# A change to a kernel

A Trainium2 kernel in raw Bass. Each change is traced through the code before it is run; then its result is given, and at the end why.

## The inputs

From the reference program:

~~~python
kernel_name = 'mk_xattn_seq_d1_seqx_r2_9019f8'
~~~

The reference program's inputs, by name, type and shape:

~~~text
x: float32 [8, 1024, 1024]
ctx_2048: float32 [8, 64, 1024]
mask_BxS2_bf1: bool [8, 64]
L0_xattn_Wq: float32 [1024, 1024]
L0_xattn_Wk: float32 [1024, 1024]
L0_xattn_Wv: float32 [1024, 1024]
L0_xattn_Wo: float32 [1024, 1024]
L0_xattn_ln_gamma: float32 [1024]
L0_xattn_ln_beta: float32 [1024]
L0_xattn_gate: float32 [1]
~~~

## The kernel

This version passes the check below. Parts that the changes do not touch are left out, as marked.

~~~python
from contextlib import ExitStack
import concourse.bass as bass
from concourse import mybir
ALU = mybir.AluOpType
ACT = mybir.ActivationFunctionType
AX = mybir.AxisListType
F32 = mybir.dt.float32
F32R = mybir.dt.float32r
U8 = mybir.dt.uint8
P = 128
EPS = 1e-5
HEAD = 64
BIG = 2.0 ** 100
KIB = 1024
def xattn_kernel(nc, x, x_t, ctx_x, mask, wq_b, wk_t, wv_t, wo_t, gamma, beta, gate, out):
    rows, D = x.shape
    B, S = mask.shape
    T = rows // B
    NC = D // P
    CT = B * S // P
    HC = NC // 2
    HD = D // 2
    HT = 512
    assert T == 1024 and D == 1024 and B == 8 and S == 64
    ROUNDS = 2 * B
    STEPS = 14 * ROUNDS
    P1, P5, P6, P3, P7, P2, P4 = range(7)
    QW = 256
    PROBS = 7
    TURNED = 3
    BY_KEY = 4
# ... lines 32 to 38 stand in the diff
    with ExitStack() as ctx:
        ARENA = 218
        arena = ctx.enter_context(nc.sbuf_tensor("arena", [P, ARENA * KIB], U8))
        origin = nc.sbuf_base - ARENA * KIB
        def at(name, kib, shape, dt=F32):
            return nc.alloc_sbuf_tensor_at(name, shape, dt, offset=origin + kib * KIB)
        def sb(name, shape, dt=F32):
            return ctx.enter_context(nc.sbuf_tensor(name, shape, dt))
        def sem(name):
            return ctx.enter_context(nc.semaphore(name))
        def sems(name, n):
            return [sem(f"{name}{i}") for i in range(n)]
        banks = ctx.enter_context(nc.psum_tensor("banks", [P, 8, 512], F32))
        parts = at("parts", 0, [P, 7, 2, HC, HD], F32R)
        b_raw = at("b_raw", 112, [P, 3, HC, HD])
        xq = at("xq", 136, [P, 3, HC, HT])
        a_sum = at("a_sum", 160, [P, 2, HC, 2, P])
        a_ring = at("a_ring", 168, [P, 2, 2, HC, 2, P], F32R)
# ... lines 57 to 62 stand in the diff
        p_by_key = at("p_by_key", 130, [P, BY_KEY - 1, HT])
        wo_quarter = at("wo_quarter", 200, [P, 2, 4, QW])
        wo_sum = at("wo_sum", 208, [P, 4, QW])
        wo_ring = at("wo_ring", 212, [P, 3, 2, QW], F32R)
# ... lines 67 to 73 stand in the diff
        m_stage = [at("m_stage0", 184, [P, B, HD]), at("m_stage1", 152, [P, B, HD]), at("m_stage2", 168, [P, B, HD])]
        ident = sb("ident", [P, P])
        mask_f = sb("mask_f", [P, B, S])
        p_by_key0 = nc.alloc_sbuf_tensor_at("p_by_key0", [P, HT], F32, offset=nc.sbuf_base - B * S * 4)
        mask_u8 = sb("mask_u8", [P, B, S], U8)
        gamma_s = sb("gamma_s", [P, NC])
        beta_s = sb("beta_s", [P, NC])
        gate_s = sb("gate_s", [P, 1])
        tanh_gate = sb("tanh_gate", [P, 1])
        stats = sb("stats", [P, CT, 2, 6])
        mean_var = sb("mean_var", [P, CT, 2])
        neg_half = sb("neg_half", [P, 1])
        var_eps = sb("var_eps", [P, CT])
        neg_mean = sb("neg_mean", [P, CT])
        rstd = sb("rstd", [P, CT])
        some_key = sb("some_key", [P, B])
        key_rec = sb("key_rec", [P, B])
        v_scale = sb("v_scale", [P, CT])
# ... lines 92 to 101 left out
        ctx_in = sems("ctx_in", CT)
# ... lines 103 to 117 left out
        k_done = sem("k_done")
        k_hi_made = sem("k_hi_made")
        k_lo_made = sem("k_lo_made")
        wo_quarter_in = sems("wo_quarter_in", 2)
        wo_summed = sem("wo_summed")
        wo_hi_made = sem("wo_hi_made")
        wo_lo_made = sem("wo_lo_made")
        wo_split_stored = sems("wo_split_stored", 3)
        m_done = sem("m_done")
        m_copied_a = sem("m_copied_a")
        m_copied_b = sem("m_copied_b")
# ... lines 129 to 136 stand in the diff
        sum_made = sem("sum_made")
        a_hi_made = sem("a_hi_made")
        a_lo_made = sem("a_lo_made")
        b_hi_made = sem("b_hi_made")
        b_lo_made = sem("b_lo_made")
        t_made = sem("t_made")
        mask_made = sem("mask_made")
        item_done = sem("item_done")
        copied = sem("copied")
        added = sem("added")
        q_in = sems("q_in", 4)
        q_stored = sems("q_stored", 4)
# ... lines 149 to 154 stand in the diff
        sum_done = sem("sum_done")
        rec_done = sem("rec_done")
        probs_done = sem("probs_done")
        p_transposed = sem("p_transposed")
        turned = sem("turned")
        p_stored = sems("p_stored", TURNED)
        p_in = sems("p_in", BY_KEY)
        p_hi_made = sem("p_hi_made")
        p_lo_made = sem("p_lo_made")
        o_done = sem("o_done")
# ... lines 165 to 168 left out
        others = [("K", 1, c) for c in range(2, NC)] + [("V", half, c) for half in range(2) for c in range(NC)]
        TURNS = [[("K", 0, c)] for c in range(NC)] + [[("K", 1, 0)], [("K", 1, 1)]]
        for i in range(2 * NC):
            TURNS.append([("M", i // NC, i % NC), others.pop(0)])
# ... lines 173 to 175 left out
        OPS = [op for turn in TURNS for op in turn]
        ITEMS = len(OPS)
        GROUPS = 2 * NC
        LEAD = 4
        def wait_item_used(eng, w):
            kind, half, c = OPS[w]
            if kind == "M":
                eng.wait_ge(m_done, 4 * (NC * half + c + 1))
            elif c == NC - 1:
                eng.wait_ge(k_done if kind == "K" else v_done, HC * (half + 1))
            else:
                eng.wait_ge(kv_used, (14 if kind == "V" else 0) + 7 * half + c + 1)
        def raw_item(w):
            return w_raw[w // 8 % 2][:, w % 8, :]
        def weight_item(w):
            kind, half, c = OPS[w]
            src = {"K": wk_t, "M": wq_b, "V": wv_t}[kind]
            return src[c * P:(c + 1) * P, half * HD:(half + 1) * HD]
# ... lines 194 to 198 left out
        ON_F = (P5, P3, P2)
# ... lines 200 to 208 left out
        def sum_operands(n, k):
            if k == P5:
                return a_quad(n, 1, 0), a_quad(n, 1, 1), ALU.add
            if k == P6:
                return a_sum[:, 0], a_quad(n, 0, 0), ALU.subtract
            if k == P3:
                return a_quad(n, 0, 1), a_sum[:, 1], ALU.subtract
            return a_quad(n, 0, 0), a_quad(n, 1, 0), ALU.subtract
        def wait_quad(eng, n, half):
# ... lines 218 to 220 left out
            else:
                eng.wait_ge(o_made, NC * (n - ROUNDS) + HC * (half + 1))
# ... lines 223 to 231 left out
        def wait_b(eng, rnd, slot):
            if rnd > 0:
                eng.wait_ge(b_in[slot], (32 if slot == 2 else 16) * rnd)
            elif slot == 2:
                for i in range(HC):
                    eng.wait_ge(b22_in[i], 16)
            else:
                for i in range(NC * slot, NC * slot + HC):
# ... lines 240 to 244 left out
        def refills(s):
            return [(rnd, q) for rnd in range(B) for q in range(14) if refill_step(rnd, q) == s]
# ... lines 247 to 261 left out
        def quad_rows(ap, n, q):
            base = n % ROUNDS * HT
            rr, nh = q // 2, q % 2
            return ap[base:base + HT, :].rearrange("(g r i) d -> i r g d", g=2, r=2)[:, rr, :, nh * HD:(nh + 1) * HD]
        UNITS = 8 * ROUNDS
        MAX, EXP, SUM, TURN, FETCH = 0, 2, 4, 6, 9
        AHEAD_PE, AHEAD = 9, 12
        def values_at(u):
            return 56 * (ROUNDS + u // 8 - 1) + 7 * (u % 8) - 9
        def split_slot(u):
            return (values_at(u) - 9) // 4
        def evac_slot(u):
            return (values_at(u) + 2) // 4
        SOFT = []
        for u in range(UNITS):
            SOFT.append(split_slot(u) - (AHEAD_PE if u < ON_PE else AHEAD))
            if u > 0:
# ... lines 279 to 284 stand in the diff
            return probs[:, u % PROBS, :]
        def by_key(u):
            if u < ON_PE:
                return banks[:, 6, :]
            i = (u - ON_PE) % BY_KEY
            return p_by_key[:, i - 1, :] if i else p_by_key0[:]
        def o_bank(u):
            return banks[:, 7 if u < ON_PE or u % 2 else 6, :]
        def wait_by_key(eng, u):
            if u < ON_PE:
# ... lines 295 to 299 left out
        def _(sp):
# ... lines 301 to 303 left out
            def load_wo_quarter(i):
# ... lines 305 to 309 left out
                for quad in range(4):
                    rows_ = HD * (quad // 2) + c * P
                    cols = HD * (quad % 2) + h * QW
                    sp.dma_start(wo_quarter[:, i % 2, quad, :], wo_t[rows_:rows_ + P, cols:cols + QW]
                                 ).then_inc(wo_quarter_in[i % 2], 16)
            def load_x(y):
                n, half = y // 2, y % 2
                b, blk = n // 2, n % 2
                src = x_t[b * D + half * HD:b * D + (half + 1) * HD, blk * HT:(blk + 1) * HT]
                sp.dma_start(xq[:, y % 3], src.rearrange("(c p) t -> p c t", p=P)).then_inc(x_in[y % 3], 16)
            def load_b(slot, rnd, half, nh):
                src = m_scr[rnd, half * HD:(half + 1) * HD, nh * HD:(nh + 1) * HD]
                sp.dma_start(b_raw[:, slot], src.rearrange("(c p) n -> p c n", p=P)).then_inc(b_in[slot], 16)
            def store_m(i):
                half, c = i // NC, i % NC
                rows_, cols = slice(c * P, (c + 1) * P), slice(half * HD, (half + 1) * HD)
                sp.wait_ge(m_copied_a, 4 * i + 4)
                sp.wait_ge(m_copied_b, 4 * i + 4)
                first = m_stage[i % 3][:, 0, :]
                if half == 0 and c >= HC:
                    sp.dma_start(m_scr[0, rows_, cols], first).then_inc(m_stored[i % 3], 16)
                elif c < HC:
                    sp.dma_start(b_raw[:, half, c, :], first).then_inc(m_stored[i % 3], 16)
                else:
                    sp.dma_start(b_raw[:, 2, c - HC, :], first).then_inc(b22_in[c - HC], 16)
# ... lines 335 to 343 stand in the diff
            sp.dma_start(gamma_s[:], gamma).then_inc(consts_in, 16)
            sp.dma_start(beta_s[:], beta).then_inc(consts_in, 16)
            for w in range(16):
                load_weight(w)
            sp.dma_start(gate_s[:], gate.partition_broadcast(P)).then_inc(gate_in, 16)
            sp.dma_start(mask_u8[:], mask.partition_broadcast(P)).then_inc(mask_in, 16)
            ahead = 16
            for t in range(ITEMS):
                kind, half, c = OPS[t]
                if kind == "M":
                    store_m(NC * half + c)
# ... lines 355 to 357 left out
                if kind == "K" and half == 0 and c in (5, 7):
                    load_x((c - 5) // 2)
                if (kind, half, c) == ("V", 1, 0):
# ... lines 361 to 365 left out
            def load_s(u):
# ... lines 367 to 370 left out
                elif u >= PROBS + ON_PE:
                    sp.wait_ge(turned, u - PROBS - ON_PE + 1)
                elif u >= PROBS:
# ... lines 374 to 377 left out
                src = s_scr[base:base + HT, j * P:(j + 1) * P].rearrange("(t i) n -> i t n", i=P)
                sp.dma_start(prob(u).rearrange("p (t n) -> p t n", t=4), src).then_inc(s_in[u % PROBS], 16)
            def store_p(u):
                v = u - ON_PE
                sp.wait_ge(turned, v + 1)
                to = p_scr[v].rearrange("(h k) i n -> k h i n", h=4)
                for i in range(4):
                    sp.dma_start(to[:, :, i, :], p_turned[v % TURNED][i * Q32:(i + 1) * Q32, :].rearrange(
                        "k (h n) -> k h n", h=4)).then_inc(p_stored[v % TURNED], 16)
            def fetch_p(u):
                v = u - ON_PE
                if v == 0:
                    sp.wait_ge(mask_made, ROUNDS)
                elif v == 1:
                    sp.wait_ge(b_lo_made, 14 * B)
                elif v >= BY_KEY:
                    sp.wait_ge(p_lo_made, u - BY_KEY + 1)
                sp.wait_ge(p_stored[v % TURNED], 64 * (v // TURNED + 1))
                sp.dma_start(by_key(u), p_scr[v].rearrange("p i n -> p (i n)")).then_inc(p_in[v % BY_KEY], 16)
# ... lines 397 to 405 stand in the diff
                sp.wait_ge(q_stored[q], 16 * n)
                sp.dma_start(c_out[:, q], quad_rows(x, n, q)).then_inc(q_in[q], 16)
            def load_first_x():
                sp.dma_start(first_x[:], quad_rows(x, ROUNDS, 0)).then_inc(q_in[0], 16)
            def after_product(n, k):
                scores_round = n < ROUNDS
                done = 3 * n if scores_round else 3 * ROUNDS + 7 * (n - ROUNDS) + k + 1
                if k == P3:
                    sp.wait_ge(added, done + 1 if scores_round else done)
                    store_quad(n, 1)
# ... lines 416 to 427 left out
            def load_wo_part(k, c):
                if c == 0:
                    sp.wait_ge(item_done, 2 * (14 * (B - 1) + 7 + k + 1))
# ... lines 431 to 434 left out
            def slot(z):
                s, g = z // 2, z % 2
                n, k = s // 7, s % 7
                for u in units(soft_slot, z - FETCH):
# ... lines 439 to 442 left out
                if g == 0:
# ... lines 444 to 453 left out
                    for rnd, q in refills(s - 1):
                        if q == 7:
                            sp.wait_ge(b_lo_made, 14 * rnd + 8)
                            sp.wait_ge(t_made, 8 * rnd + 6)
                            if rnd == 0:
                                for i in range(HC, NC):
                                    sp.wait_ge(m_stored[i % 3], 32 * (i // 3 + 1))
                            load_b(2, rnd, 1, 0)
                        if rnd + 1 < B:
# ... lines 463 to 478 left out
                for u in units(soft_slot, z - TURN):
                    if ON_PE <= u < ON_PE + 4:
                        store_p(u)
                for u in units(soft_slot, z + 3):
# ... lines 483 to 492 left out
                if z == 2 * 99:
                    sp.wait_ge(v_zeroed, 1)
                    for i in range(2):
                        sp.wait_ge(v_stored[i], 16)
                    for four in range(2):
                        load_v(0, four)
                for u in units(evac_slot, z):
# ... lines 500 to 503 left out
                for u in units(soft_slot, z - TURN):
                    if u >= ON_PE + 4:
                        store_p(u)
            for z in range(2 * STEPS):
                slot(z)
                for i in range(28):
                    if 2 * (14 * (B - 1) + 8) + (18 * i // 28) == z:
# ... lines 511 to 518 left out
        def _(pool):
# ... lines 520 to 525 left out
            for i in range(CT):
# ... lines 527 to 530 left out
            for w in range(ITEMS):
                hi, lo = w_ring[:, w % 8, 0, :], w_ring[:, w % 8, 1, :]
                pool.wait_ge(w_hi_made, w + 1)
                nc.gpsimd.tensor_tensor(lo, raw_item(w), hi.bitcast(F32), ALU.subtract).then_inc(w_lo_made, 1)
            def sum_a(n, k):
# ... lines 536 to 540 left out
                elif k == P6:
                    pool.wait_ge(sum_made, 4 * n + 1)
                    pool.wait_ge(a_lo_made, 7 * (n - 1) + P7 + 1)
                elif k == P3:
# ... lines 545 to 550 left out
            def normalise(u):
                pr = prob(u).rearrange("p (g s) -> p g s", s=S)
                rec = row_rec[:, u % 2, :].unsqueeze(2).to_broadcast([P, 8, S])
                pool.wait_ge(rec_done, u + 1)
                nc.gpsimd.tensor_tensor(pr, pr, rec, ALU.mult).then_inc(probs_done, 1)
            def split_p_lo(u):
                pool.wait_ge(p_hi_made, u + 1)
                if u == ON_PE:
                    pool.wait_ge(p_lo_made, ON_PE)
                nc.gpsimd.tensor_tensor(p_parts[:, u % 2, 1, :], by_key(u), p_parts[:, u % 2, 0, :].bitcast(F32),
                                        ALU.subtract).then_inc(p_lo_made, 1)
            for s in range(90, STEPS):
                n, k = s // 7, s % 7
                if k == P5 and n >= ROUNDS:
                    sum_a(n, P3)
                if k == P6 and n >= ROUNDS:
# ... lines 567 to 573 stand in the diff
                            split_p_lo(u)
                    for u in units(soft_slot, z - SUM):
                        normalise(u)
                    if k == P4 and ROUNDS <= n + 1 < 2 * ROUNDS:
                        sum_a(n + 1, (P5, P6)[z % 2])
        @block.scalar
        def _(act):
            def split_weight_hi(w):
                act.wait_ge(w_in[w % 16], 16 * (w // 16 + 1))
                if w >= 8:
                    wait_item_used(act, w - 8)
                nc.scalar.copy(w_ring[:, w % 8, 0, :], raw_item(w)).then_inc(w_hi_made, 1)
            def normalise_context(i):
                act.wait_ge(neg_mean_made, i + 1)
                n = D if i < CT - 1 else HD
                nc.scalar.activation(ctx_n[:, i, 0:n], ctx_n[:, i, 0:n], ACT.Identity, bias=neg_mean[:, i:i + 1],
                                     scale=rstd[:, i:i + 1]).then_inc(normed if i < CT - 1 else last_normed, 1)
            def split_ctx_hi(c):
                act.wait_ge(a_scaled, c + 1)
                nc.scalar.copy(a_parts[:, 0, c, :], a_scaled_t[:, c, :]).then_inc(ctx_hi_made, 1)
            def copy_k_hi(half):
                for p in range(HC):
                    act.wait_ge(k_done, HC * half + p + 1)
                    nc.scalar.mul(k_half[half][:, 0, p, :], banks[:, HC * half + p, :], HEAD ** -0.5
                                  ).then_inc(k_hi_made, 1)
            def copy_m(i, p):
                act.wait_ge(m_done, 4 * i + p + 1)
                if p == 0:
                    wait(act, m_stored[i % 3], 32 * (i // 3) - (16 if i == 15 else 0))
                    if i == 15:
                        act.wait_ge(b22_in[0], 16)
# ... lines 605 to 618 stand in the diff
                split_weight_hi(w)
            for c in range(NC):
                split_ctx_hi(c)
                if c in (1, 3):
                    split_weight_hi(2 + c // 2)
            act.wait_ge(gate_in, 16)
            nc.scalar.activation(tanh_gate[:], gate_s[:], ACT.Tanh).then_inc(gate_ready, 1)
            def split_a_hi(s):
                n, k = s // 7, s % 7
                if k in A_QUAD:
                    wait_quad(act, n, A_QUAD[k][1])
# ... lines 630 to 635 left out
                nc.scalar.copy(a_ring[:, s % 2, 0], a_source(n, k)).then_inc(a_hi_made, 1)
            def split_b_hi(rnd, q):
                k, c = q // 2, 2 * (q % 2)
                if 0 < rnd < B:
                    act.wait_ge(item_done, 2 * (14 * (rnd - 1) + 7 + k + 1))
                elif rnd == 0 and q == 0:
                    act.wait_ge(w_lo_made, 40)
                elif rnd == 0 and q == 2:
                    act.wait_ge(m_done, 4 * GROUPS)
                elif rnd == 0 and q == 4:
                    act.wait_ge(v_stored[0], 16)
                elif rnd == 0 and q == 6:
                    for w in range(40, 44):
                        wait_item_used(act, w)
                elif rnd == 0 and q == 8:
                    act.wait_ge(v_done, 2 * CT)
                elif rnd == 0 and q == 12:
# ... lines 653 to 655 left out
                elif k == P3:
                    wait_b(act, rnd, 2)
                elif k == P2:
# ... lines 659 to 661 left out
                nc.scalar.copy(parts[:, k, 0, c:c + 2, :], b_raw[:, B_HOME[k], c:c + 2, :]).then_inc(b_hi_made, 1)
            def round_wo(w):
# ... lines 664 to 667 left out
                nc.scalar.copy(wo_ring[:, w % 3, 0, :], wo_source(w)).then_inc(wo_hi_made, 1)
# ... lines 669 to 673 left out
            def bank_pair(n, k):
                return banks[:, 4:6, :] if k in ON_F else banks[:, 2 * (n % 2):2 * (n % 2) + 2, :]
            def copy_out(n, k):
                if n < ROUNDS and k in FIRST_USE:
# ... lines 678 to 682 left out
                    nc.scalar.copy(c_out[:, TARGET[k]], bank_pair(n, k)).then_inc(copied, 1)
            def put_mask(n):
# ... lines 685 to 691 left out
                src = mask_f[:, n // 2:n // 2 + 1, :].to_broadcast([P, 2 * NC, S])
                to = banks[:, 2 * (n % 2):2 * (n % 2) + 2, :].rearrange("p g (h s) -> p (g h) s", s=S)
                nc.scalar.copy(to, src).then_inc(mask_made, 1)
            def exponential(u):
                act.wait_ge(max_done, u + 1)
                for g in range(8):
                    cols = slice(g * S, (g + 1) * S)
                    last = nc.scalar.activation(prob(u)[:, cols], prob(u)[:, cols], ACT.Exp,
                                                bias=neg_max[:, u % 2, g:g + 1])
                last.then_inc(exp_done, 1)
            def split_p_hi(u):
                wait_by_key(act, u)
                if u == 0:
# ... lines 705 to 710 stand in the diff
                act.wait_ge(o_done, u + 1)
                if j % HC == 0:
                    wait_pair_free(act, y)
                to, src = xq[:, y % 3, j % HC, :], o_bank(u)
                if u >= ON_PE:
                    to = to.rearrange("p (t i q) -> p i t q", t=4, i=4)
                    src = src.rearrange("p (i t q) -> p i t q", t=4, i=4)
                nc.scalar.copy(to, src).then_inc(o_made, 1)
            for t in range(ITEMS):
                kind, half, c = OPS[t]
                if t + LEAD < ITEMS:
                    split_weight_hi(t + LEAD)
                if kind == "M":
                    for p in range(4):
                        copy_m(NC * half + c, p)
                        if (half, c) == (1, 5) and p % 2 == 1:
                            split_b_hi(0, p // 2)
                elif c == NC - 1 and kind == "K":
# ... lines 729 to 735 stand in the diff
            put_mask(0)
# ... lines 737 to 743 stand in the diff
                for w in wo_pieces(s - 1):
                    store_wo_split(w)
                if s > 0:
                    copy_out((s - 1) // 7, (s - 1) % 7)
                if s % 7 == 1 and s // 7 + 1 < ROUNDS:
                    put_mask(s // 7 + 1)
                for rnd, q in refills(s):
                    split_b_hi(rnd, q)
                for w in wo_pieces(s):
                    round_wo(w)
                for z in (2 * s, 2 * s + 1):
                    for u in units(split_slot, z):
                        split_p_hi(u)
                    for u in units(evac_slot, z):
# ... lines 758 to 763 stand in the diff
                dve.wait_ge(ctx_in[i], 16)
                nc.vector.bn_stats(stats[:, i, h, :], ctx_n[:, i, h * 512:(h + 1) * 512]).then_inc(stats_made, 1)
            def take_neg_mean(i):
                dve.wait_ge(rstd_made, i + 1)
                nc.vector.scalar_tensor_tensor(out=neg_mean[:, i:i + 1], in0=mean_var[:, i, 0:1], scalar=-1.0,
                                               in1=rstd[:, i:i + 1], op0=ALU.mult, op1=ALU.mult
                                               ).then_inc(neg_mean_made, 1)
            for i in range(CT):
                take_stats(i, 0)
                take_stats(i, 1)
# ... lines 774 to 780 left out
            take_neg_mean(CT - 1)
            last = ctx_n[:, CT - 1, HD:D]
            nc.vector.tensor_scalar(last, last, mean_var[:, CT - 1, 0:1], rstd[:, CT - 1:CT],
                                    ALU.subtract, ALU.mult).then_inc(last_normed, 1)
            def scale_context(c):
                dve.wait_ge(a_transposed, c + 1)
                nc.vector.tensor_scalar(a_scaled_t[:, c, :], banks[:, c, :], gamma_s[:, c:c + 1], beta_s[:, c:c + 1],
                                        ALU.mult, ALU.add).then_inc(a_scaled, 1)
            def split_ctx_lo(c):
                dve.wait_ge(ctx_hi_made, c + 1)
                nc.vector.tensor_tensor(a_parts[:, 1, c, :], a_scaled_t[:, c, :], a_parts[:, 0, c, :].bitcast(F32),
                                        ALU.subtract).then_inc(ctx_lo_made, 1)
            dve.wait_ge(consts_in, 32)
            for c in range(NC):
# ... lines 795 to 797 left out
            for c in range(HC, NC):
                split_ctx_lo(c)
            dve.wait_ge(mask_in, 16)
            nc.vector.tensor_scalar(mask_f[:], mask_u8[:], -1.0, BIG, ALU.add, ALU.mult).then_inc(mask_step, 1)
# ... lines 802 to 804 left out
            nc.vector.tensor_scalar(some_key[:], some_key[:], BIG, 1.0 / BIG, ALU.add, ALU.mult).then_inc(mask_step, 1)
# ... lines 806 to 808 left out
            nc.vector.tensor_tensor(key_rec[:], key_rec[:], some_key[:], ALU.mult).then_inc(mask_step, 1)
# ... lines 810 to 812 left out
            for h in range(2):
                rr = slice(h * S, (h + 1) * S)
                nc.vector.tensor_scalar(v_scale[rr, :], by_parity[rr, :, h], tanh_gate[rr, 0:1], None, ALU.mult
                                        ).then_inc(mask_step, 1)
            def split_k_lo(half):
                for p in range(HC):
                    dve.wait_ge(k_hi_made, HC * half + p + 1)
                    nc.vector.scalar_tensor_tensor(out=k_half[half][:, 1, p, :], in0=banks[:, HC * half + p, :],
                                                   scalar=HEAD ** -0.5, in1=k_half[half][:, 0, p, :].bitcast(F32),
                                                   op0=ALU.mult, op1=ALU.subtract).then_inc(k_lo_made, 1)
            def copy_m(i, p):
                dve.wait_ge(m_done, 4 * i + p + 1)
                if p == 0:
                    wait(dve, m_stored[i % 3], 32 * (i // 3) - (16 if i == 15 else 0))
                    if i == 15:
                        dve.wait_ge(b22_in[0], 16)
# ... lines 829 to 840 stand in the diff
                nc.vector.tensor_tensor(a_ring[:, s % 2, 1], a_source(n, k), a_ring[:, s % 2, 0].bitcast(F32),
                                        ALU.subtract).then_inc(a_lo_made, 1)
            def split_b_lo(rnd, q):
                k, c = q // 2, 2 * (q % 2)
                dve.wait_ge(b_hi_made, 14 * rnd + q + 1)
                nc.vector.tensor_tensor(parts[:, k, 1, c:c + 2, :], b_raw[:, B_HOME[k], c:c + 2, :],
                                        parts[:, k, 0, c:c + 2, :].bitcast(F32), ALU.subtract).then_inc(b_lo_made, 1)
            def sum_b(rnd, k, h):
                r0, r1, r2 = (b_raw[:, i, 2 * h:2 * h + 2, :] for i in range(3))
                if k == P5:
                    wait_b(dve, rnd, 1)
                    dve.wait_ge(b_lo_made, 14 * rnd + h + 1)
                    to, one, two = r0, r1, r0
                elif k == P6:
                    wait_b(dve, rnd, 2)
                    dve.wait_ge(b_lo_made, 14 * rnd + 2 + h + 1)
                    to, one, two = r0, r2, r0
                elif k == P7:
                    dve.wait_ge(t_made, 8 * rnd + h + 1)
                    to, one, two = r1, r2, r1
                else:
                    dve.wait_ge(t_made, 8 * rnd + 2 + h + 1)
                    dve.wait_ge(b_lo_made, 14 * rnd + 10 + h + 1)
                    to, one, two = r2, r2, r0
                nc.vector.tensor_tensor(to, one, two, ALU.subtract).then_inc(t_made, 1)
            def sum_wo(w):
# ... lines 867 to 871 left out
                if k == P5:
                    to, one, two = t1, b12, b11
                elif k == P7:
                    to, one, two = t3, b22, b12
                elif k == P6:
                    dve.wait_ge(wo_summed, 4 * (w // 7) + 1)
                    to, one, two = t2, b22, t1
                else:
                    dve.wait_ge(wo_summed, 4 * (w // 7) + 3)
                    to, one, two = t4, b21, t2
                nc.vector.tensor_tensor(to, one, two, ALU.subtract).then_inc(wo_summed, 1)
            def split_wo_lo(w):
                dve.wait_ge(wo_hi_made, w + 1)
                nc.vector.tensor_tensor(wo_ring[:, w % 3, 1, :], wo_source(w), wo_ring[:, w % 3, 0, :].bitcast(F32),
                                        ALU.subtract).then_inc(wo_lo_made, 1)
            def sum_a(n, k):
# ... lines 888 to 895 left out
                elif k == P6:
# ... lines 897 to 899 left out
                elif k == P3:
# ... lines 901 to 911 left out
            def bank_pair(n, k):
                return banks[:, 4:6, :] if k in ON_F else banks[:, 2 * (n % 2):2 * (n % 2) + 2, :]
# ... lines 914 to 936 left out
            def row_max(u):
                dve.wait_ge(s_in[u % PROBS], 16 * (u // PROBS + 1))
                wait(dve, exp_done, u - 1)
                nc.vector.tensor_reduce(neg_max[:, u % 2, :], prob(u).rearrange("p (g s) -> p g s", s=S),
                                        AX.X, ALU.max, negate=True).then_inc(max_done, 1)
            def sum_rows(u):
                dve.wait_ge(exp_done, u + 1)
                nc.vector.reduce_sum(row_sum[:, u % 2, :], prob(u).rearrange("p (g s) -> p g s", s=S),
                                     AX.X).then_inc(sum_done, 1)
                dve.wait_ge(sum_done, u + 1)
                wait(dve, probs_done, u - 1)
                nc.vector.reciprocal(row_rec[:, u % 2, :], row_sum[:, u % 2, :]).then_inc(rec_done, 1)
            def turn_blocks(u):
                v = u - ON_PE
                dve.wait_ge(probs_done, u + 1)
                wait(dve, p_stored[v % TURNED], 64 * (v // TURNED))
                if v == TURNED - 1:
# ... lines 954 to 959 stand in the diff
                                        ALU.subtract).then_inc(p_lo_made, 1)
            for t in range(ITEMS):
                kind, half, c = OPS[t]
                if kind == "M":
                    for p in range(4):
                        copy_m(NC * half + c, p)
                        if (half, c) == (1, 5) and p % 2 == 1:
                            split_b_lo(0, p // 2)
                        if (half, c) == (1, 6) and p % 2 == 1:
# ... lines 969 to 977 stand in the diff
                sum_b(0, P6, h)
            split_a_lo(0)
# ... lines 980 to 996 stand in the diff
                    if s == 0:
                        for h in range(2):
                            sum_b(0, P7, h)
                    if k == P5:
                        sum_a(n, P3)
                    if k == P6:
                        sum_a(n, P7)
                    if k == P4 and n + 1 < ROUNDS:
                        sum_a(n + 1, P5)
                    if s > 0:
                        add_out((s - 1) // 7, (s - 1) % 7)
                refill(s)
                for w in wo_pieces(s):
                    split_wo_lo(w)
                for w in wo_pieces(s + 1):
                    if WO_ORDER[w % 7] in (P5, P7, P6, P4):
                        sum_wo(w)
# ... lines 1014 to 1027 stand in the diff
        def _(pe):
            pe.wait_ge(ident_made, 1)
            for i in range(CT):
                if i < CT - 1:
                    pe.wait_ge(normed, i + 1)
                else:
                    pe.wait_ge(last_normed, 2)
                for c in range(NC):
                    t = pe.transpose(banks[:, c, i * P:(i + 1) * P], ctx_n[:, i, c * P:(c + 1) * P], ident[:])
                    if i == CT - 1:
                        t.then_inc(a_transposed, 1)
            def three(to, w_parts, m_parts, first, last, joined=False):
                (wh, wl), (mh, ml) = w_parts, m_parts
                pe.matmul(to, wl, mh, start=first, stop=False, skip_group_check=joined)
                pe.matmul(to, wh, ml, start=False, stop=False, skip_group_check=joined)
                return pe.matmul(to, wh, mh, start=False, stop=last, skip_group_check=joined)
            def k_tile(w, p):
                _, half, c = OPS[w]
                cols = slice(p * P, (p + 1) * P)
                if c == 0:
                    pe.wait_ge(a_scaled, HC * half + p + 1)
                if half == 0 and p == 0:
                    pe.wait_ge(ctx_lo_made, c + 1)
                m = three(banks[:, HC * half + p, :], [w_ring[:, w % 8, t, cols] for t in range(2)],
                          [a_parts[:, t, c, :] for t in range(2)], c == 0, c == NC - 1)
                if c == NC - 1:
                    m.then_inc(k_done, 1)
                elif p == HC - 1:
                    m.then_inc(kv_used, 1)
            def m_pair(w, p):
                _, half, c = OPS[w]
                pair = 4 * (NC * half + c) + p
                if c == 0:
                    pe.wait_ge(k_lo_made, max(HC * half + p + 1, 2 * (p % 2) + 2))
                if pair >= 2:
                    pe.wait_ge(m_copied_a, pair - 1)
                    pe.wait_ge(m_copied_b, pair - 1)
                for t_w, t_k in ((1, 0), (0, 1), (0, 0)):
                    for h in range(2):
                        rr = slice(h * HEAD, (h + 1) * HEAD)
                        m = pe.matmul(banks[:, 2 * (p % 2) + h, :], w_ring[rr, w % 8, t_w, p * P:(p + 1) * P],
                                      k_half[half][rr, t_k, p, :], start=t_w == 1, stop=t_w == 0 and t_k == 0)
                m.then_inc(m_done, 1)
            def v_tile(w, i):
                _, half, c = OPS[w]
                if c == 0:
# ... lines 1074 to 1080 stand in the diff
                    m.then_inc(v_done, 1)
                elif i == CT - 1:
                    m.then_inc(kv_used, 1)
            first = 0
            for turn in TURNS:
                for quarter in range(4):
                    for w in range(first, first + len(turn)):
                        tile = {"K": k_tile, "M": m_pair, "V": v_tile}[OPS[w][0]]
                        if len(turn) == 1:
                            if quarter == 0:
                                pe.wait_ge(w_lo_made, w + 1)
                            tile(w, quarter)
                        elif quarter % 2 == 0:
# ... lines 1094 to 1096 left out
                            tile(w, quarter + 1)
                first += len(turn)
            def transpose_p(u):
                pe.wait_ge(probs_done, u + 1)
                wait(pe, p_lo_made, u)
                for t in range(4):
                    cols = slice(t * P, (t + 1) * P)
                    m = pe.transpose(banks[:, 6, cols], prob(u)[:, cols], ident[:])
                m.then_inc(p_transposed, 1)
            def values(u):
                m, j = u // 8, u % 8
# ... lines 1108 to 1114 stand in the diff
                n, k = s // 7, s % 7
                rnd = s // 14
                if g == 0:
                    pe.wait_ge(a_lo_made, s + 1)
                    if n % 2 == 0 and rnd < B:
                        pe.wait_ge(b_lo_made, 14 * rnd + 2 * k + 2)
                    if n == ROUNDS:
                        pe.wait_ge(wo_part_in[k], 64)
                    if s == 0:
# ... lines 1124 to 1130 stand in the diff
                        if k == P6:
                            pe.wait_ge(copied, 4 * n + 1)
                        if k == P3:
                            pe.wait_ge(copied, 4 * n + 2)
                        if k == P7:
                            pe.wait_ge(copied, 4 * n + 3)
                        if k == P2:
                            pe.wait_ge(added, 3 * n + 1)
                        if k == P4:
                            pe.wait_ge(added, 3 * n + 2)
                        if k == P5:
# ... lines 1142 to 1144 left out
                    else:
# ... lines 1146 to 1148 left out
                        elif k == P5:
# ... lines 1150 to 1154 left out
                to = banks[:, 4 + g, :] if k in ON_F else banks[:, 2 * (n % 2) + g, :]
                opens = k in ON_F[::2] or (k == P1 and n >= ROUNDS)
                for c in range(HC):
                    last = three(to, [a_ring[:, s % 2, t, c, g, :] for t in range(2)],
                                 [parts[:, k, t, c, :] for t in range(2)], opens and c == 0, c == HC - 1, True)
                    if c == HC - 1:
                        last.then_inc(item_done, 1)
                    for u in units(values_at, 4 * (2 * s + g) + c):
                        values(u)
                    for u in units(values_at, 4 * (2 * s + g) + c + 11):
# ... lines 1165 to 1168 left out
def kernel(x, ctx_2048, mask_BxS2_bf1, L0_xattn_Wq, L0_xattn_Wk, L0_xattn_Wv, L0_xattn_Wo,
# ... lines 1170 to 1192 left out
    args = [nc.dram_tensor(name, a.shape, mybir.dt.from_np(a.dtype), kind="ExternalInput").ap()
            for name, a in arrays.items()]
    out = nc.dram_tensor("out", (b * t, d), F32, kind="ExternalOutput").ap()
# ... lines 1196 to 1198 left out
~~~

## The check

Each version is built for the chip and then run in the instruction-level simulator with its race detector on. The run must end, and the outputs must be finite and agree with the reference within bounds. A version can fail by a data race, a semaphore race, a deadlock, NaN or inf, wrong values, a read of memory that it has not written, or a refusal by the build. The simulator fills memory that was never written with NaN and refuses most reads of bytes that still belong to an earlier tile.

## Change 1, to the kernel above

~~~diff
--- before.py
+++ after.py
@@ -32,7 +32,7 @@
     Q32 = 32
     m_scr = nc.dram_tensor("m_scratch", [B, D, D], F32, kind="Internal").ap()
     s_scr = nc.dram_tensor("s_scratch", [rows, D], F32, kind="Internal").ap()
-    v_scr = nc.dram_tensor("v_scratch", [B * S, NC, 2, P], F32, kind="Internal").ap()
+    v_scr = nc.dram_tensor("v_scratch", [B * S, D], F32, kind="Internal").ap()
     wo_scr = nc.dram_tensor("wo_split_scratch", [7, P, 2, HC, HD], F32, kind="Internal").ap()
     ON_PE = 16
     p_scr = nc.dram_tensor("p_scratch", [8 * ROUNDS - ON_PE, P, 4, P], F32, kind="Internal").ap()
@@ -57,6 +57,7 @@
         c_out = at("c_out", 184, [P, 4, 2, HD])
         p_parts = at("p_parts", 112, [P, 2, 2, HT], F32R)
         v_diag = at("v_diag", 120, [P, NC, 2, P], F32R)
+        v_raw = at("v_raw", 120, [P, NC, 2, P])
         probs = at("probs", 200, [P, PROBS, HT])
         p_turned = [at(f"p_turned{i}", kib, [P, HT]) for i, kib in enumerate((214, 216, 128))]
         first_x = at("first_x", 214, [P, 2, HD])
@@ -67,7 +68,7 @@
         w_raw = [at("w_raw0", 0, [P, 8, HD]), at("w_raw1", 200, [P, 8, HD])]
         k_half = [at(f"k_half{h}", 32 - 16 * h, [P, 2, HC, B * S], F32R) for h in range(2)]
         w_ring = at("w_ring", 48, [P, 8, 2, HD], F32R)
-        v_out = [at("v_out0", 32, [P, CT, HC, 2, P], F32R), at("v_out1", 96, [P, CT, HC, 2, P], F32R)]
+        v_out = [at("v_out0", 32, [P, CT, HD]), at("v_out1", 96, [P, CT, HD])]
         a_parts = at("a_parts", 80, [P, 2, NC, B * S], F32R)
         ctx_n = at("ctx_n", 184, [P, CT, D])
         a_scaled_t = at("a_scaled_t", 152, [P, NC, B * S])
@@ -129,8 +130,7 @@
         m_stored = sems("m_stored", 3)
         b22_in = sems("b22_in", 4)
         v_done = sem("v_done")
-        v_hi_made = sem("v_hi_made")
-        v_lo_made = sem("v_lo_made")
+        v_made = sem("v_made")
         v_stored = sems("v_stored", 2)
         x_in = sems("x_in", 3)
         b_in = sems("b_in", 3)
@@ -149,6 +149,8 @@
         wo_part_in = sems("wo_part_in", 7)
         v_zeroed = sem("v_zeroed")
         v_in = sems("v_in", 2)
+        v_hi_made = sem("v_hi_made")
+        v_lo_made = sem("v_lo_made")
         s_in = sems("s_in", PROBS)
         max_done = sem("max_done")
         exp_done = sem("exp_done")
@@ -279,6 +281,8 @@
                 SOFT[u] = max(SOFT[u], SOFT[u - 1] + 1)
         def soft_slot(u):
             return SOFT[u]
+        def v_split(z):
+            return [(b, four) for b in range(B) for four in range(2) if values_at(16 * b + 4 * four) // 4 - 3 == z]
         def units(when, now):
             return [u for u in range(UNITS) if when(u) == now]
         def prob(u):
@@ -335,9 +339,8 @@
                 sp.dma_start(m_scr[1:B, rows_, cols].rearrange("b p n -> p b n"), m_stage[i % 3][:, 1:B]
                              ).then_inc(m_stored[i % 3], 16)
             def store_v(half):
-                sp.wait_ge(v_lo_made, CT * (half + 1))
-                to = v_scr[:, HC * half:HC * (half + 1)].rearrange("(i p) g t e -> p i (g t e)", p=P)
-                sp.dma_start(to, v_out[half][:].rearrange("p i g t e -> p i (g t e)").bitcast(F32)
+                sp.wait_ge(v_made, CT * (half + 1))
+                sp.dma_start(v_scr[:, HD * half:HD * (half + 1)].rearrange("(i p) e -> p i e", p=P), v_out[half][:]
                              ).then_inc(v_stored[half], 16)
             for i in range(CT):
                 sp.dma_start(ctx_n[:, i, :], ctx_x[i * P:(i + 1) * P, :]).then_inc(ctx_in[i], 16)
@@ -397,9 +400,8 @@
             def load_v(b, four):
                 for h in range(2):
                     rr = slice(h * HEAD, (h + 1) * HEAD)
-                    src = v_scr[b * S:(b + 1) * S, 4 * four:4 * four + 4, :, rr].rearrange("s g t e -> s (g t) e")
-                    to = v_diag[rr, 4 * four:4 * four + 4, :, rr].rearrange("s g t e -> s (g t) e")
-                    sp.dma_start(to.bitcast(F32), src).then_inc(v_in[four], 16)
+                    src = v_scr[b * S:(b + 1) * S, HD * four:HD * (four + 1)].rearrange("s (g e) -> s g e", g=4)
+                    sp.dma_start(v_raw[rr, 4 * four:4 * four + 4, 1, rr], src[:, :, rr]).then_inc(v_in[four], 16)
             def store_quad(n, q):
                 sp.dma_start(quad_rows(s_scr if n < ROUNDS else out, n, q), c_out[:, q]).then_inc(q_stored[q], 16)
             def load_quad(n, q):
@@ -567,7 +569,7 @@
                     sum_a(n, P7)
                 if s == 98:
                     pool.wait_ge(b_lo_made, 14 * (B - 1) + 10)
-                    nc.gpsimd.memset(v_diag[:].bitcast(F32), 0.0).then_inc(v_zeroed, 1)
+                    nc.gpsimd.memset(v_raw[:], 0.0).then_inc(v_zeroed, 1)
                 for z in (2 * s, 2 * s + 1):
                     for u in units(split_slot, z):
                         if u >= ON_PE:
@@ -605,14 +607,14 @@
                 to = m_stage[i % 3][:, :, 2 * p * S:(2 * p + 1) * S]
                 nc.scalar.copy(to, banks[:, 2 * (p % 2), :].rearrange("p (b s) -> p b s", s=S)
                                ).then_inc(m_copied_a, 1)
-            def copy_v_hi(half, i):
+            def copy_v(half, i):
                 act.wait_ge(v_done, CT * half + i + 1)
                 if i == 0 and half == 0:
                     act.wait_ge(mask_step, 7)
                 if i == 0 and half == 1:
                     act.wait_ge(v_done, 2 * CT)
-                nc.scalar.activation(v_out[half][:, i, :, 0, :], banks[:, 4 + i, :].rearrange("p (g e) -> p g e", g=HC), ACT.Copy,
-                                     scale=v_scale[:, i:i + 1]).then_inc(v_hi_made, 1)
+                nc.scalar.activation(v_out[half][:, i, :], banks[:, 4 + i, :], ACT.Copy, scale=v_scale[:, i:i + 1]
+                                     ).then_inc(v_made, 1)
             for i in range(CT):
                 normalise_context(i)
             for w in range(2):
@@ -705,6 +707,10 @@
                     act.wait_ge(t_made, 8 * B)
                 wait(act, o_done, u - 1)
                 nc.scalar.copy(p_parts[:, u % 2, 0, :], by_key(u)).then_inc(p_hi_made, 1)
+            def split_v_hi(b, four):
+                act.wait_ge(v_in[four], 32 * (b + 1))
+                half = slice(4 * four, 4 * four + 4)
+                nc.scalar.copy(v_diag[:, half, 0, :], v_raw[:, half, 1, :]).then_inc(v_hi_made, 1)
             def copy_o(u):
                 m, j = u // 8, u % 8
                 y = 2 * (ROUNDS + m) + j // HC
@@ -729,7 +735,7 @@
                     copy_k_hi(half)
                 elif c == NC - 1 and half == 0:
                     for i in range(CT):
-                        copy_v_hi(0, i)
+                        copy_v(0, i)
             for q in range(2, 4):
                 split_b_hi(0, q)
             split_a_hi(0)
@@ -737,7 +743,7 @@
             for q in range(4, 6):
                 split_b_hi(0, q)
             for i in range(CT):
-                copy_v_hi(1, i)
+                copy_v(1, i)
             for s in range(STEPS):
                 if s + 1 < STEPS:
                     split_a_hi(s + 1)
@@ -758,6 +764,8 @@
                         copy_o(u)
                     for u in units(soft_slot, z - EXP):
                         exponential(u)
+                    for b, four in v_split(z):
+                        split_v_hi(b, four)
         @block.vector
         def _(dve):
             def take_stats(i, h):
@@ -829,12 +837,6 @@
                 to = m_stage[i % 3][:, :, (2 * p + 1) * S:(2 * p + 2) * S]
                 nc.vector.tensor_copy(to, banks[:, 2 * (p % 2) + 1, :].rearrange("p (b s) -> p b s", s=S)
                                       ).then_inc(m_copied_b, 1)
-            def split_v_lo(half, i):
-                dve.wait_ge(v_hi_made, CT * half + i + 1)
-                nc.vector.scalar_tensor_tensor(out=v_out[half][:, i, :, 1, :],
-                                               in0=banks[:, 4 + i, :].rearrange("p (g e) -> p g e", g=HC),
-                                               scalar=v_scale[:, i:i + 1], in1=v_out[half][:, i, :, 0, :].bitcast(F32),
-                                               op0=ALU.mult, op1=ALU.subtract).then_inc(v_lo_made, 1)
             def split_a_lo(s):
                 n, k = s // 7, s % 7
                 dve.wait_ge(a_hi_made, s + 1)
@@ -954,6 +956,11 @@
                     dve.wait_ge(b_lo_made, 14 * B)
                 nc.vector.transpose(p_turned[v % TURNED][:].rearrange("p (h t k) -> p h t k", h=4, t=4),
                                     prob(u).rearrange("p (t h k) -> p h t k", h=4, t=4)).then_inc(turned, 1)
+            def split_v_lo(b, four):
+                dve.wait_ge(v_hi_made, 2 * b + four + 1)
+                half = slice(4 * four, 4 * four + 4)
+                nc.vector.tensor_tensor(v_diag[:, half, 1, :], v_raw[:, half, 1, :], v_diag[:, half, 0, :].bitcast(F32),
+                                        ALU.subtract).then_inc(v_lo_made, 1)
             def split_p_lo(u):
                 dve.wait_ge(p_hi_made, u + 1)
                 nc.vector.tensor_tensor(p_parts[:, u % 2, 1, :], banks[:, 6, :], p_parts[:, u % 2, 0, :].bitcast(F32),
@@ -969,9 +976,6 @@
                             sum_b(0, P5, p // 2)
                 elif c == NC - 1 and kind == "K":
                     split_k_lo(half)
-                elif c == NC - 1 and half == 0:
-                    for i in range(CT):
-                        split_v_lo(0, i)
             for q in range(2, 4):
                 split_b_lo(0, q)
             for h in range(2):
@@ -980,17 +984,12 @@
             for q in range(4, 6):
                 split_b_lo(0, q)
             sum_a(0, P5)
-            for i in range(2):
-                split_v_lo(1, i)
             for s in range(STEPS):
                 n, k = s // 7, s % 7
                 if s > 0 and n >= ROUNDS:
                     add_out((s - 1) // 7, (s - 1) % 7)
                 if s + 1 < STEPS:
                     split_a_lo(s + 1)
-                if s == 0:
-                    for i in range(2, CT):
-                        split_v_lo(1, i)
                 if n < ROUNDS:
                     if k == P1:
                         sum_a(n, P6)
@@ -1014,14 +1013,16 @@
                 for z in (2 * s, 2 * s + 1):
                     for u in units(soft_slot, z - SUM):
                         sum_rows(u)
-                    for u in units(soft_slot, z - MAX):
-                        row_max(u)
                     for u in units(split_slot, z):
                         if u < ON_PE:
                             split_p_lo(u)
                     for u in units(soft_slot, z - TURN):
                         if u >= ON_PE:
                             turn_blocks(u)
+                    for u in units(soft_slot, z - MAX):
+                        row_max(u)
+                    for b, four in v_split(z):
+                        split_v_lo(b, four)
             for g in range(2):
                 add_last(g)
         @block.tensor
@@ -1074,7 +1075,7 @@
                     if half == 0:
                         pe.wait_ge(k_lo_made, HC + i + 1)
                     else:
-                        pe.wait_ge(v_lo_made, i + 1)
+                        pe.wait_ge(v_made, i + 1)
                 m = three(banks[:, 4 + i, :], [a_parts[:, t, c, i * P:(i + 1) * P] for t in range(2)],
                           [w_ring[:, w % 8, t, :] for t in range(2)], c == 0, c == NC - 1)
                 if c == NC - 1:
@@ -1108,7 +1109,7 @@
                 pe.wait_ge(p_lo_made, u + 1)
                 wait(pe, o_made, u if u < ON_PE else u - 1)
                 if j % 4 == 0 and m % 2 == 0:
-                    pe.wait_ge(v_in[j // 4], 32 * (m // 2 + 1))
+                    pe.wait_ge(v_lo_made, m + j // 4 + 1)
                 three(o_bank(u), [v_diag[:, j, t, :] for t in range(2)], [p_parts[:, u % 2, t, :] for t in range(2)],
                       True, True).then_inc(o_done, 1)
             def item(s, g):
@@ -1124,7 +1125,7 @@
                         pe.wait_ge(m_copied_a, 4 * GROUPS)
                         pe.wait_ge(m_copied_b, 4 * GROUPS)
                     if s == 1:
-                        pe.wait_ge(v_lo_made, CT + 2)
+                        pe.wait_ge(v_made, CT + 2)
                     if k == P1 and n < ROUNDS:
                         pe.wait_ge(mask_made, n + 1)
                     if n < ROUNDS:
~~~

### Trace

1. Hunks, in order.
   - `v_scr` becomes [512, 1024].
   - `v_raw` is new at KiB 120, F32 over `v_diag`'s 8 KiB.
   - `v_out` becomes [P, 4, 512], 8 KiB each at 32 and 96.
   - `v_made` is added; `v_hi_made` and `v_lo_made` get a new meaning.
   - `v_split(z)` is new.
   - `store_v` stores plain V; `load_v` loads plain V into index 1 of `v_raw`.
   - The memset names `v_raw`.
   - `copy_v` replaces `copy_v_hi`, and `split_v_hi` is new on ACT.
   - The old DVE `split_v_lo` and its three call sites go; a new one comes.
   - `row_max` moves behind `split_p_lo` and `turn_blocks`.
   - PE waits change in `v_tile`, `values` and at s == 1.

2. Shapes. `v_scr[:, 512*half:...]` as "p i e" is [128, 4, 512], equal to `v_out[half]`. In `load_v` the source is [64, 4, 64] after `src[:, :, rr]`, and the destination `v_raw[rr, 4 slots, 1, rr]` is [64, 4, 64]. Column 512*four + 128*g + e of token b*64+s lands at partition 64h+s, group 4*four+g, columns rr, so each head's block sits on the diagonal. The old layout gave the same places.

3. Who writes every byte PE reads in `v_diag`? The memset zeroes all 8 KiB and increments `v_zeroed`; SP waits `v_zeroed` before `load_v(0, four)`. ACT waits `v_in[four] >= 32(b+1)` (two DMAs of 16) and copies all 128 columns of index 1 into index 0, zeros included. DVE then overwrites index 1 with raw minus hi. Off the diagonal that is 0 - 0, so the zeros survive for the next b, whose load rewrites the diagonal blocks only. F32 and F32R are both 4 bytes, so addresses agree, and the DVE write is exactly in place: each element is read at the address it is written to.

4. Counts. `values_at(16b+4four)` = 56(15+2b) + 28four - 9. For b=0 this is 831 and 859; //4 gives 207 and 214, so `v_split` hits z = 204 and 211. For b=1: 943 and 971, z = 232 and 239. For b=7: z = 400 and 407, below 448. The order is (0,0),(0,1),(1,0)..., so DVE's wait `2*b + four + 1` matches the ACT increment. PE waits `m + j//4 + 1` with m = 2b, the same number. Odd m reuses the same b.

5. Could ACT overwrite hi of (b, four) while PE reads it? ACT waits `v_in` for b+1, which follows the load. The load's own condition after the first is in left-out lines 500-503; it is untouched and already had to protect both halves from PE. Unit 11, the last reader of groups 0 to 3 for b=0, has values_at 908 (z = 227) and evac slot 227. A load there comes before the split at 232. The chain ACT read, `v_hi_made`, DVE, `v_lo_made`, PE, `o_done` orders the reads before such a load.

6. Does the earlier wait make a cycle? ACT at z=204 needs SP past z=198, which needs the pool's memset at s=98 (`b_lo_made` 108) and `v_stored`. PE's first dependence is at z=207, later than DVE's z=204. For b=1, ACT stalls at z=232 (s=116) at most until SP reaches about 227. PE up to z=227 uses step 113, whose `split_a_hi` was issued at ACT s=112, and DVE's `split_a_lo` likewise. `split_p_hi(11)` is at slot (908-9)//4 = 224. Everything SP visibly needs lies before the stall.

7. Moved `row_max(u)`: it waits `exp_done` u-1, meaning exp of u-2, which ACT issues by slot z. In front of it now stands `split_p_lo`, which needs `p_hi_made` from ACT's slot z, and ACT issues `split_p_hi` before `exponential` and before `split_v_hi`. `turn_blocks` needs `probs_done` from two slots earlier and an earlier store. ACT's `exponential(u)` comes at z+2. No ring. On `neg_max`, the double-buffer wait is unchanged.

8. Old waits on DVE removed with `split_v_lo`: `v_hi_made` up to 8, implying V matmuls done. Which DVE writes leaned on it? `parts[:, k, 1]` over `w_ring` and `a_parts` (KiB 48-112) waits `b_hi_made`, and ACT's q == 8 waits `v_done` 8; q == 6 waits for weight items. `a_sum` and `a_ring` do not touch V storage. `sum_b` carries its own waits. That suspicion dissolves.

9. `v_out0` at 32-40 lies over `k_half0` (32-48). M half 0 is i = 0..7, while V half 0 c=7 comes after M i=11; PE matmuls complete in program order, so `v_done` covers those reads. `parts[:,2]` (32-48) waits `v_stored[0]`. `v_out1` at 96-104 lies over the lo half of `a_parts`, and `act.wait_ge(v_done, 2 * CT)` is kept. The q == 12 guard is in left-out lines, unchanged.

10. PSUM. V half 1 tile i writes bank 4+i after `v_made >= i+1`; only ACT reads that bank now, so one wait covers it. At s=1, `v_made >= CT + 2` = 6 frees banks 4 and 5 for P5. Banks 6 and 7: their copies precede ACT's exponentials in its strict FIFO, then `exp_done`, pool and `probs_done` lead to the first transpose; SP's wait of `v_made` 8 in `store_v` also precedes the later loads. Bank sharing does not occur.

11. Operands: ACT Copy from PSUM to F32 SBUF with a [P,1] scale, ACT copy SBUF to F32R, and DVE `tensor_tensor` with both inputs starting at partition 0. The pool touches SBUF only. Semaphores grow by one. The hi/lo arithmetic is unchanged, since plain fp32 passes through DRAM exactly.

12. Riskiest access: DVE's in-place lo over freshly loaded `v_raw`, closed by `dve.wait_ge(v_hi_made, 2 * b + four + 1)` behind ACT's `v_in` wait. No fault was found in the printed lines; the remaining doubt is the unseen reload condition. The forecast is a pass.

Verdict before the run: it passes the check (chance of passing: 88 in 100).

### Result

The version read memory that it had not written, or went out of bounds.

~~~text
RuntimeError: Attempt to read data for sbuf tensor v_raw_57 (id: 15) accessed memory that's potentially conflicting with
  - v_diag_56 (line 44, 
~~~

## Trying a fix

The message, cut after `(line 44, `, says that a read through `v_raw` meets bytes held by `v_diag`. Both names cover the 8 KiB at KiB 120, and the change added the second. The memset and `load_v` write through `v_raw`; `split_v_hi` and `split_v_lo` write through `v_diag`. After (0, 0), all 128 columns of index 1 in groups 0 to 3 were last written through `v_diag`. The load for b = 1 renews only the diagonal blocks through `v_raw`, yet `split_v_hi` reads every column through it. Step 3 followed those surviving zeros as values, without their owner. The cut message does not show which unit failed. A repair can give all accesses one owner. `v_diag` with `bitcast(F32)` keeps layout, in-place split and the plain V store; reloading zeros would need extra transfers.

~~~diff
--- before.py
+++ after.py
@@ -58,5 +58,4 @@
         p_parts = at("p_parts", 112, [P, 2, 2, HT], F32R)
         v_diag = at("v_diag", 120, [P, NC, 2, P], F32R)
-        v_raw = at("v_raw", 120, [P, NC, 2, P])
         probs = at("probs", 200, [P, PROBS, HT])
         p_turned = [at(f"p_turned{i}", kib, [P, HT]) for i, kib in enumerate((214, 216, 128))]
@@ -402,5 +401,6 @@
                     rr = slice(h * HEAD, (h + 1) * HEAD)
                     src = v_scr[b * S:(b + 1) * S, HD * four:HD * (four + 1)].rearrange("s (g e) -> s g e", g=4)
-                    sp.dma_start(v_raw[rr, 4 * four:4 * four + 4, 1, rr], src[:, :, rr]).then_inc(v_in[four], 16)
+                    to = v_diag[rr, 4 * four:4 * four + 4, 1, rr]
+                    sp.dma_start(to.bitcast(F32), src[:, :, rr]).then_inc(v_in[four], 16)
             def store_quad(n, q):
                 sp.dma_start(quad_rows(s_scr if n < ROUNDS else out, n, q), c_out[:, q]).then_inc(q_stored[q], 16)
@@ -570,5 +570,5 @@
                 if s == 98:
                     pool.wait_ge(b_lo_made, 14 * (B - 1) + 10)
-                    nc.gpsimd.memset(v_raw[:], 0.0).then_inc(v_zeroed, 1)
+                    nc.gpsimd.memset(v_diag[:].bitcast(F32), 0.0).then_inc(v_zeroed, 1)
                 for z in (2 * s, 2 * s + 1):
                     for u in units(split_slot, z):
@@ -711,5 +711,5 @@
                 act.wait_ge(v_in[four], 32 * (b + 1))
                 half = slice(4 * four, 4 * four + 4)
-                nc.scalar.copy(v_diag[:, half, 0, :], v_raw[:, half, 1, :]).then_inc(v_hi_made, 1)
+                nc.scalar.copy(v_diag[:, half, 0, :], v_diag[:, half, 1, :].bitcast(F32)).then_inc(v_hi_made, 1)
             def copy_o(u):
                 m, j = u // 8, u % 8
@@ -960,6 +960,6 @@
                 dve.wait_ge(v_hi_made, 2 * b + four + 1)
                 half = slice(4 * four, 4 * four + 4)
-                nc.vector.tensor_tensor(v_diag[:, half, 1, :], v_raw[:, half, 1, :], v_diag[:, half, 0, :].bitcast(F32),
-                                        ALU.subtract).then_inc(v_lo_made, 1)
+                nc.vector.tensor_tensor(v_diag[:, half, 1, :], v_diag[:, half, 1, :].bitcast(F32),
+                                        v_diag[:, half, 0, :].bitcast(F32), ALU.subtract).then_inc(v_lo_made, 1)
             def split_p_lo(u):
                 dve.wait_ge(p_hi_made, u + 1)
~~~

Every write and read of the 8 KiB now goes through `v_diag`, so no byte changes owner between the splits and the next load. Addresses, element sizes, counts and the space total stay as they were, and the float32 views follow those of the old memset and load. The remaining risk is a fault hidden behind this one: the reload condition is likely in left-out lines 500 to 503, and the earlier ACT wait could still stall. The printed slots speak against it. Chance of passing: 88 in 100.

The patched version passed the check.

The pass confirms that one name for the splits, the memset and the load satisfies the check; the patched version was not run on a chip. Addresses, values and waits are the same as before, so it only quiets the check. It gives up just the name `v_raw`. The forecast's "Every write and read of the 8 KiB" is too wide: `b_raw`, KiB 112 to 136, covers it earlier. What the reload waits for stands in left-out lines, so that part of the forecast rests on the pass and not on printed code.

## Why change 1 failed

The check's description says that most reads of bytes that still belong to an earlier tile are refused, and the message shows that ownership goes by tensor name: a read through `v_raw` met bytes of `v_diag`. Before the change, the memset, the loads and PE's reads all named `v_diag`, with float32 views where needed.

Only the checker objects, by the printed code: the off-diagonal bytes hold 0 - 0, and the diagonal is reloaded. The patch satisfies the check rather than curing wrong arithmetic.

The trace in hindsight. Step 3 went wrong. It stated that "the zeros survive for the next b, whose load rewrites the diagonal blocks only", which is true of the values, but it assumed that surviving zeros may be read under either name. It traced the bytes that PE reads as `v_diag`, and did not repeat that for the `v_raw` reads at b = 1.

Step 12 picked the DVE in-place access and closed it with a semaphore wait, which orders the access but does not change which name owns the bytes. It also placed the remaining doubt in the unseen reload condition, which the patch left as it was. The slot numbers in step 4 recount correctly. The patched version kept those waits and counts and passed.

To carry over. When a change puts two tensor names on the same bytes, follow the last writer's name through the second loop trip as well as the first, and compare the region reloaded under the reading name with the whole region read. Correct values and correct waits alone are not enough for this check.
